# A change to a kernel

A Trainium2 kernel in Tile. Each change is traced through the code before it is run; then its result is given, and at the end why.

## The reference

~~~python
import numpy as np
import jax
import jax.numpy as jnp
def _softmax(x, axis=-1):
    return jax.nn.softmax(x, axis=axis)
def _gelu(x):
    return jax.nn.gelu(x, approximate=True)
def _silu(x):
    return jax.nn.silu(x)
def _sigmoid(x):
    return jax.nn.sigmoid(x)
def _layernorm(x, axis=-1, eps=1e-05):
    m = jnp.mean(x, axis=axis, keepdims=True)
    v = jnp.var(x, axis=axis, keepdims=True)
    return (x - m) / jnp.sqrt(v + eps)
def _scatter_add(tgt, idx, src, axis=0):
    return tgt.at[idx].add(src)
def _segment_sum(src, seg, n):
    return jax.ops.segment_sum(src, seg, n)
kernel_name = 'mk_xattn_seq_d1_seqx_r4_088bf2'
def setup_inputs(seed: int=0):
    np.random.seed(seed)
    _w = jnp.asarray
    def _rec_inputs():
        import jax
        import jax.numpy as jnp
        _rk = jax.random.key(seed)
        x = -0.000719 + 1.001 * jax.random.normal(jax.random.fold_in(_rk, 1), (8, 112, 320), jnp.float32)
        _lenS = 112 - jax.random.randint(jax.random.fold_in(_rk, 7), (8,), 0, max(1, 112 // 4) + 1, jnp.int32)
        _lenS2 = 375 - jax.random.randint(jax.random.fold_in(_rk, 8), (8,), 0, max(1, 375 // 4) + 1, jnp.int32)
        _ctx_2048P = jax.random.normal(jax.random.fold_in(_rk, 11), (8, 16, 512), jnp.float32)
        _ctx_2048c = jax.random.dirichlet(jax.random.fold_in(_rk, 511), 0.3 * jnp.ones((16,), jnp.float32), (8, 375))
        _ctx_2048t = jnp.einsum('bsk,bkd->bsd', _ctx_2048c, _ctx_2048P)
        _ctx_2048t = _ctx_2048t * jax.lax.rsqrt(jnp.mean(jnp.square(_ctx_2048t)) + 1e-12) * 0.953939
        ctx_2048 = 0.00257118 + 0.99863 * (_ctx_2048t + 0.3 * jax.random.normal(jax.random.fold_in(_rk, 611), (8, 375, 512), jnp.float32))
        fside_S_0 = jax.random.uniform(jax.random.fold_in(_rk, 12), (112,), jnp.float32, 0.0, 0.999706)
        return (x, ctx_2048, fside_S_0)
    x, ctx_2048, fside_S_0 = _rec_inputs()
    def _L0_xattn_setup():
        import jax, jax.numpy as jnp
        import numpy as np
        HEADS = 20
        NUM_TOKENS = 4
        IP_SCALE = 1.0
        SEM_SCALE = 0.5
        RESCALE = 1.0
        EPS = 1e-12
        def _l2norm(x, axis=-1):
            n = jnp.sqrt(jnp.sum(x * x, axis=axis, keepdims=True))
            return x / jnp.maximum(n, EPS)
        key = jax.random.key(seed)
        ks = jax.random.split(key, 10)
        B, S, C = (2, 256, 320)
        T, E = (81, 512)
        inp = {'hidden_states': jax.random.normal(ks[0], (B, S, C), jnp.float32), 'encoder_hidden_states': jax.random.normal(ks[1], (B, T, E), jnp.float32), 'spatial_mask': jax.random.uniform(ks[2], (S,), jnp.float32), 'W_q': jax.random.normal(ks[3], (C, C), jnp.float32) * C ** (-0.5), 'W_k': jax.random.normal(ks[4], (E, C), jnp.float32) * E ** (-0.5), 'W_v': jax.random.normal(ks[5], (E, C), jnp.float32) * E ** (-0.5), 'W_k_ip': jax.random.normal(ks[6], (E, C), jnp.float32) * E ** (-0.5), 'W_v_ip': jax.random.normal(ks[7], (E, C), jnp.float32) * E ** (-0.5), 'W_out': jax.random.normal(ks[8], (C, C), jnp.float32) * C ** (-0.5), 'b_out': jnp.zeros((C,), jnp.float32)}
        return inp
    _L0_xattn_all = _L0_xattn_setup()
    _L0_xattn_in = {k: v for k, v in _L0_xattn_all.items() if k in ('W_q', 'W_k', 'W_v', 'W_k_ip', 'W_v_ip', 'W_out', 'b_out')}
    del _L0_xattn_all
    return {'x': x, 'ctx_2048': ctx_2048, 'fside_S_0': fside_S_0, 'L0_xattn_W_q': _L0_xattn_in['W_q'], 'L0_xattn_W_k': _L0_xattn_in['W_k'], 'L0_xattn_W_v': _L0_xattn_in['W_v'], 'L0_xattn_W_k_ip': _L0_xattn_in['W_k_ip'], 'L0_xattn_W_v_ip': _L0_xattn_in['W_v_ip'], 'L0_xattn_W_out': _L0_xattn_in['W_out'], 'L0_xattn_b_out': _L0_xattn_in['b_out']}
def reference(x, ctx_2048, fside_S_0, L0_xattn_W_q, L0_xattn_W_k, L0_xattn_W_v, L0_xattn_W_k_ip, L0_xattn_W_v_ip, L0_xattn_W_out, L0_xattn_b_out):
    import jax
    import jax.numpy as jnp
    def _L0_xattn_ref(hidden_states, encoder_hidden_states, spatial_mask, W_q, W_k, W_v, W_k_ip, W_v_ip, W_out, b_out):
        import jax, jax.numpy as jnp
        import numpy as np
        HEADS = 20
        NUM_TOKENS = 4
        IP_SCALE = 1.0
        SEM_SCALE = 0.5
        RESCALE = 1.0
        EPS = 1e-12
        def _l2norm(x, axis=-1):
            n = jnp.sqrt(jnp.sum(x * x, axis=axis, keepdims=True))
            return x / jnp.maximum(n, EPS)
        B, S, C = hidden_states.shape
        H = HEADS
        Dh = C // H
        attn_scale = Dh ** (-0.5)
        residual = hidden_states
        text_ehs = encoder_hidden_states[:, :-NUM_TOKENS]
        ip_ehs = encoder_hidden_states[:, -NUM_TOKENS:]
        def heads(x):
            return x.reshape(B, -1, H, Dh).transpose(0, 2, 1, 3)
        q = heads(hidden_states @ W_q)
        k_t = heads(text_ehs @ W_k)
        v_t = heads(text_ehs @ W_v)
        scores_t = jnp.einsum('bhsd,bhtd->bhst', q, k_t) * attn_scale
        probs_t = jax.nn.softmax(scores_t, axis=-1)
        text_out = jnp.einsum('bhst,bhtd->bhsd', probs_t, v_t)
        text_out = text_out.transpose(0, 2, 1, 3).reshape(B, S, C)
        k_ip = heads(ip_ehs @ W_k_ip)
        v_ip = heads(ip_ehs @ W_v_ip)
        attn_scores = jnp.einsum('bhsd,bhnd->bhsn', q, k_ip) * attn_scale
        qsem = jnp.einsum('bhst,bte->bhse', probs_t, text_ehs)
        qsem = _l2norm(qsem)
        ip_n = _l2norm(ip_ehs)
        sem = jnp.einsum('bhse,bne->bhsn', qsem, ip_n)
        sem = jax.lax.stop_gradient(sem)
        fused = attn_scores + SEM_SCALE * sem
        probs_ip = jax.nn.softmax(fused, axis=-1)
        probs_ip = probs_ip * spatial_mask[None, None, :, None]
        ip_out = jnp.einsum('bhsn,bhnd->bhsd', probs_ip, v_ip)
        ip_out = ip_out.transpose(0, 2, 1, 3).reshape(B, S, C)
        out = text_out + IP_SCALE * ip_out
        out = out @ W_out + b_out
        out = out + residual
        return out / RESCALE
    x = _L0_xattn_ref(x, ctx_2048, fside_S_0, L0_xattn_W_q, L0_xattn_W_k, L0_xattn_W_v, L0_xattn_W_k_ip, L0_xattn_W_v_ip, L0_xattn_W_out, L0_xattn_b_out)
    return x
_drawn_inputs = setup_inputs
def setup_inputs(seed=0):
    import zlib
    import numpy as np
    out = dict(_drawn_inputs(seed))
    spreads = {'L0_xattn_b_out': (0.0, 0.1)}
    factors = {}
    for name, (base, spread) in spreads.items():
        noise = np.random.default_rng([zlib.crc32(name.encode()), seed]).standard_normal(out[name].shape)
        drawn = base * np.exp(spread * noise) if base else spread * noise
        out[name] = jnp.asarray(drawn.astype(out[name].dtype))
    for name, factor in factors.items():
        out[name] = (out[name] * factor).astype(out[name].dtype)
    return out
~~~

## The kernel

This version passes the check below. Parts that the changes do not touch are left out, as marked.

~~~python
from contextlib import ExitStack
import concourse.bass as bass
import concourse.tile as tile
from concourse import mybir
from concourse.masks import make_identity
from concourse._compat import with_exitstack
F32 = mybir.dt.float32
AF = mybir.ActivationFunctionType
ALU = mybir.AluOpType
AX = mybir.AxisListType
HEADS = 20
NIP = 4
SEM_SCALE = 0.5
EPS = 1e-12
@with_exitstack
def kernel_body(
    ctx: ExitStack,
    tc: tile.TileContext,
    x: bass.AP,
    ehs: bass.AP,
    smask: bass.AP,
    w_q: bass.AP,
# ... lines 23 to 29 left out
):
    nc = tc.nc
    P = 128
    B, S, C = x.shape
    T, E = ehs.shape[1:]
    H = HEADS
    D = C // H
    TT = T - NIP
    NT = (T + P - 1) // P
    TP = NT * P
    NE = E // P
    HC = P // D
    NC = (C + P - 1) // P
    CP = NC * P
    FULL = C // P
    REST = C - FULL * P
    RG = 32
    HN = H * NIP
    VW = NIP + 1 + D
    UW = TT + VW
    UV = UW - D
    SCALE = D ** -0.5
    N = B * NIP
    GROUP = 4
    NG = H // GROUP
    BLK = TP // RG
    QN = P // RG
    WC = [UW - c * P for c in range(NT)]
    GCOL = [sum(WC[:c]) for c in range(NT + 1)]
    GW = GCOL[NT]
    UCOL = QN * GW
    assert (H, D, NC, NT, P) == (20, 16, 3, 3, 128) and RG == 2 * D
    groups = [[i * HC + 2 * a + r for a in range(GROUP)] for i in range(2) for r in range(2)]
    groups.append([2 * HC + a for a in range(GROUP)])
    const = ctx.enter_context(tc.tile_pool(name="const", bufs=1))
    io = ctx.enter_context(tc.tile_pool(name="io", bufs=2))
    work = ctx.enter_context(tc.tile_pool(name="work", bufs=2))
    small = ctx.enter_context(tc.tile_pool(name="small", bufs=3))
    dram = ctx.enter_context(tc.tile_pool(name="dram", bufs=2, space=bass.MemoryType.DRAM))
    ps_qd = ctx.enter_context(tc.tile_pool(name="ps_qd", bufs=4, space=bass.MemoryType.PSUM))
    ps_sc = ctx.enter_context(tc.tile_pool(name="ps_sc", bufs=2, space=bass.MemoryType.PSUM))
    ps_mm = ctx.enter_context(tc.tile_pool(name="ps_mm", bufs=2, space=bass.MemoryType.PSUM))
    def bank(name, spare=False):
        if spare:
            return ps_sc.tile([P, 512], F32, tag="sc", name=name)
        return ps_mm.tile([P, 512], F32, tag="mm", name=name)
# ... lines 76 to 79 left out
    x_sb = const.tile([S, B, C], F32, tag="x_sb", name="x_sb")
    wq_sb = const.tile([P, NC, CP], F32, tag="wq_sb", name="wq_sb")
    wk_sb = const.tile([P, NE, CP], F32, tag="wk_sb", name="wk_sb")
    wv_sb = const.tile([P, NE, C + REST], F32, tag="wv_sb", name="wv_sb")
    wip = work.tile([P, UCOL], F32, tag="u", name="wip")
    wkip_sb = wip[:, : NE * CP].rearrange("p (e f) -> p e f", f=CP)
    wvip_sb = wip[:, NE * CP : NE * (CP + C)].rearrange("p (e f) -> p e f", f=C)
    wo_sb = const.tile([P, NC, C], F32, tag="wo_sb", name="wo_sb")
    ip_sb = const.tile([N, E], F32, tag="ip_sb", name="ip_sb")
    sm_sb = const.tile([S, 1], F32, tag="sm_sb", name="sm_sb")
    bias_sb = const.tile([S, C], F32, tag="bias_sb", name="bias_sb")
    def load_channels(eng, t, w):
        eng.dma_start(t[:, :FULL, :C], w[: FULL * P, :].rearrange("(i p) f -> p i f", p=P))
        eng.dma_start(t[:REST, FULL, :C], w[FULL * P :, :])
    def load_embed(eng, t, w):
        eng.dma_start(t[:, :, :C], w.rearrange("(e p) f -> p e f", p=P))
    def spread(eng, t):
        v = t[:, :, FULL * P :].rearrange("p k (a r d) -> p k a r d", r=2, d=D)
        for a in (3, 2, 1):
            eng.tensor_copy(v[:, :, a, 0, :], v[:, :, a // 2, a % 2, :])
        eng.memset(v[:, :, :, 1, :], 0.0)
    def load_ctx(b):
        ct = io.tile([P, NT, E], F32, tag="ct", name=f"ct_{b}")
        for c in range(NT):
            rows = min(P, T - c * P)
            some = rows - rows % 16
            nc.sync.dma_start(ct[:some, c, :], ehs[b, c * P : c * P + some, :])
            if some < rows:
                nc.sync.dma_start(ct[some:rows, c, :], ehs[b, c * P + some : c * P + rows, :])
        return ct
    loaded = {0: load_ctx(0)}
    nc.scalar.dma_start(ip_sb, ehs[:, TT:, :])
    wv_in = work.tile([P, BLK, P], F32, tag="xgT", name="wv_in")
# ... lines 113 to 118 left out
    ident = const.tile([P, P], F32, tag="ident", name="ident")
    make_identity(nc, ident)
    nc.gpsimd.memset(wq_sb[REST:, FULL, :], 0.0)
    half = const.tile([P, P], F32, tag="half", name="half")
# ... lines 123 to 125 left out
    hmask = const.tile([P, HC], F32, tag="hmask", name="hmask")
# ... lines 127 to 130 left out
    emask = const.tile([P, 2], F32, tag="emask", name="emask")
# ... lines 132 to 134 left out
    ug = const.tile([P, GCOL[NT]], F32, tag="ug", name="ug")
# ... lines 136 to 138 left out
    NX = 2
    x_ring = []
    for i in range(NX):
        xt = const.tile([P, QN, TP], F32, tag=f"xg_{i}", name=f"xg_{i}")
        nc.gpsimd.memset(xt, 0.0)
        x_ring.append(xt)
    attn_ring = []
    for i in range(2):
        attn_ring.append(const.tile([S, CP], F32, tag=f"attn_{i}", name=f"attn_{i}"))
    k3 = const.tile([P, NT, GROUP, 2, D], F32, tag="k3", name="k3")
    def more_constants():
        nc.gpsimd.memset(k3[:, :, :, 1, :], 0.0)
        nc.gpsimd.memset(wo_sb[REST:, FULL, :], 0.0)
        for at in attn_ring:
            nc.gpsimd.memset(at[:, C:], 0.0)
    ipT = const.tile([P, NE, N], F32, tag="ipT", name="ipT")
    ipnT = const.tile([P, NE, N], F32, tag="ipnT", name="ipnT")
    kipb = const.tile([P, NC, B, HC, NIP], F32, tag="kipb", name="kipb")
    vipd = dram.tile([N, C], F32, tag="vipd", name="vipd", bufs=1)
    def order_values():
        wv_by = wv_sb[:, :, :C].rearrange("p e (a g d) -> p e a g d", g=NG, d=D)
        for i in range(FULL):
            nc.vector.tensor_copy(
                wv_by[:, :, :, 2 * i : 2 * i + 2, :],
                wv_in[:, :, i * P : (i + 1) * P].rearrange("p e (a r d) -> p e a r d", r=2, d=D),
            )
        nc.vector.tensor_copy(
            wv_by[:, :, :, 2 * FULL, :],
            wv_in[:, :, FULL * P :].rearrange("p e (a d) -> p e a d", d=D),
        )
    def normalised_prompts():
        sq = work.tile([N, E], F32, tag="ipn", name="ipsq", bufs=1)
        ss = small.tile([N, 1], F32, tag="ipss", name="ipss", bufs=1)
        nc.vector.tensor_tensor_reduce(
            out=sq, in0=ip_sb, in1=ip_sb, scale=1.0, scalar=0.0, op0=ALU.mult, op1=ALU.add,
            accum_out=ss,
        )
        nc.vector.tensor_scalar_max(ss, ss, EPS * EPS)
        rn = small.tile([N, 1], F32, tag="iprn", name="iprn", bufs=1)
        nc.scalar.activation(rn, ss, AF.Sqrt)
        nc.vector.reciprocal(rn, rn)
        ipn = work.tile([N, E], F32, tag="ipn", name="ipn", bufs=1)
        nc.vector.tensor_scalar(ipn, ip_sb, rn, 0.5, op0=ALU.mult, op1=ALU.mult)
        yield
        for src, dst, n in ((ipn, ipnT, "n"), (ip_sb, ipT, "r")):
            ps = bank(f"ps_ipT{n}")
            for e in range(NE):
                nc.tensor.transpose(
                    ps[:, e * N : (e + 1) * N], src[:, e * P : (e + 1) * P], ident[:N, :N]
                )
            nc.vector.tensor_copy(
                dst, ps[:, : NE * N].rearrange("p (e n) -> p e n", n=N)
            )
        yield
    def prompt_projections():
        spread(nc.gpsimd, wkip_sb)
        for i in range(NC):
# ... lines 196 to 204 left out
            kip = work.tile([P, N], F32, tag="kip", name=f"kip_{i}")
# ... lines 206 to 213 left out
        ps = bank("ps_vip")
# ... lines 215 to 218 left out
        vip = work.tile([N, C], F32, tag="vip", name="vip", bufs=1)
# ... lines 220 to 225 left out
    def project_queries(bs):
        n = len(bs)
        xT = work.tile([P, NC, 2 * S], F32, tag="xT", name=f"xT_{bs[0]}", bufs=1)
        qT = work.tile([P, NC, 2 * S], F32, tag="qT", name=f"qT_{bs[0]}", bufs=2)
        qm = work.tile([P, NC, 2, 2 * S], F32, tag="qm", name=f"qm_{bs[0]}", bufs=2)
        for j, b in enumerate(bs):
            queries[b] = (qT, qm, j)
        nc.gpsimd.memset(xT[REST:, FULL, :], 0.0)
        for i in range(NC):
            cn = min(P, C - i * P)
            if bs[0] == 0:
                ps = ps_qd.tile([P, 512], F32, tag="qd", name=f"ps_x_0_{i}")
            else:
                ps = bank(f"ps_x_{bs[0]}_{i}", spare=bs[0] > 1 and i > 0)
            for j, b in enumerate(bs):
                nc.tensor.transpose(
                    ps[:cn, j * S : (j + 1) * S], x_sb[:, b, i * P : i * P + cn], ident[:S, :S]
                )
            nc.scalar.copy(xT[:cn, i, : n * S], ps[:cn, : n * S])
            yield
        for i in range(NC):
            ps = bank(f"ps_q_{bs[0]}_{i}")
            for j in range(NC):
                nc.tensor.matmul(
                    ps[:, : n * S],
                    wq_sb[:, j, i * P : (i + 1) * P],
                    xT[:, j, : n * S],
                    start=(j == 0),
                    stop=(j == NC - 1),
                )
            for r in range(2 if i < FULL else 1):
                nc.vector.tensor_scalar_mul(
                    qm[:, i, r, : n * S], ps[:, : n * S], emask[:, r : r + 1]
                )
            nc.scalar.copy(qT[:, i, : n * S], ps[:, : n * S])
            yield
    st = {}
    def load_next(b):
        if 2 <= b < B:
            loaded[b] = load_ctx(b)
    def begin(b):
        s = st[b] = dict(ct=loaded.pop(b))
        s["ctxT"] = work.tile([P, NE, TP], F32, tag="ctxT", name=f"ctxT_{b}")
        nc.gpsimd.memset(s["ctxT"][:, :, T:], 0.0)
        s["kT"] = work.tile([P, NC, TT], F32, tag="kT", name=f"kT_{b}")
        s["vext"] = work.tile([P, NT, C + REST], F32, tag="vext", name=f"vext_{b}", bufs=1)
        s["k3"] = k3
        s["vd"] = dram.tile([TP, C], F32, tag="vd", name=f"vd_{b}")
        s["u"] = work.tile([P, UCOL], F32, tag="u", name=f"u_{b}")
        s["vr"] = work.tile([P, BLK, NG, D], F32, tag="vr", name=f"vr_{b}")
        s["ipl"] = work.tile([S, H, NIP], F32, tag="ipl", name=f"ipl_{b}")
        s["ss"] = work.tile([S, H], F32, tag="ss", name=f"ss_{b}")
        s["pvs"] = work.tile([S, H, VW], F32, tag="pvs", name=f"pvs_{b}")
        s["vip"] = work.tile([S, NIP, H, D], F32, tag="vipb", name=f"vip_{b}")
    def region(b, c):
        u = st[b]["u"].rearrange("p (q w) -> p q w", w=GW)
        return u[:, :, GCOL[c] : GCOL[c + 1]]
    def transposed_context(b):
        begin(b)
        s = st[b]
        ct, ctxT = s["ct"], s["ctxT"]
        for c in range(NT):
            rows = min(P, TT - c * P)
            ps = bank(f"ps_c_{b}_{c}", spare=b > 1 and c > 0)
            for e in range(NE):
                nc.tensor.transpose(
                    ps[:, e * P : e * P + rows],
                    ct[:rows, c, e * P : (e + 1) * P],
                    ident[:rows, :rows],
                )
            o = ctxT[:, :, c * P : c * P + rows]
            i = ps.rearrange("p (e t) -> p e t", t=P)[:, :, :rows]
            if c % 2 and b < 1:
                nc.vector.tensor_copy(o, i)
            else:
                nc.scalar.copy(o, i)
            yield
    def awake(n, end=False):
        if end:
            ps = ps_qd.tile([P, 512], F32, tag="qd", name=f"ps_w_{n}")
        else:
            ps = bank(f"ps_w_{n}", spare=True)
        for _ in range(n):
            nc.tensor.matmul(ps[:, :P], ident, ident, start=True, stop=True)
    def first_gram():
        ctxT = st[0]["ctxT"]
        banks = []
        for c in range(NT):
            banks.append(ps_qd.tile([P, 512], F32, tag="qd", name=f"ps_g_0_{c}"))
            if c == NT - 1:
                nc.gpsimd.tensor_copy(ctxT[:, :, TT:T], ipnT[:, :, :NIP])
            c0, c1 = c * P, min(c * P + P, T)
            for r in range(c + 1):
                for e in range(NE):
                    nc.tensor.matmul(
                        banks[r][:, c0 - r * P : c1 - r * P],
                        ctxT[:, e, r * P : (r + 1) * P],
                        ctxT[:, e, c0:c1],
                        start=(e == 0),
                        stop=(e == NE - 1),
                    )
                if c == NT - 1:
                    doubled(banks[r], r)
                yield
    def doubled(ps, c):
        t0 = c * P
        k = min(P, TT - t0)
        g = ug[:, GCOL[c] : GCOL[c] + T - t0]
        nc.scalar.mul(g, ps[:, : T - t0], 2.0)
        nc.gpsimd.tensor_tensor(g[:, :k], g[:, :k], half[:, :k], ALU.mult)
    def gram(b):
        ctxT = st[b]["ctxT"]
        nc.gpsimd.tensor_copy(ctxT[:, :, TT:T], ipnT[:, :, b * NIP : (b + 1) * NIP])
        for c in range(NT):
            t0 = c * P
            ps = bank(f"ps_g_{b}_{c}")
            for e in range(NE):
                nc.tensor.matmul(
                    ps[:, : T - t0],
                    ctxT[:, e, t0 : t0 + P],
                    ctxT[:, e, t0:T],
                    start=(e == 0),
                    stop=(e == NE - 1),
                )
            doubled(ps, c)
            yield
    def gram_to_groups(b, blocks):
        for q in blocks:
            for a in range(GROUP):
                nc.sync.dma_start(
                    st[b]["u"][a * RG : (a + 1) * RG, q * GW : (q + 1) * GW],
                    ug[q * RG : (q + 1) * RG, :],
                )
    def keys(b):
        s = st[b]
        for i in range(NC):
            ps = bank(f"ps_k_{b}_{i}")
            if 0 < b < B - 1 and i == FULL:
                for c in range(NT):
                    rows = min(P, TT - c * P)
                    nc.tensor.transpose(
                        ps[:, c * P : c * P + rows],
                        s["k3"][:rows, c].rearrange("p a r d -> p (a r d)"),
                        ident[:rows, :rows],
                    )
                nc.scalar.copy(s["kT"][:, i, :], ps[:, :TT])
                yield
                return
            for e in range(NE):
                nc.tensor.matmul(
                    ps[:, :TT],
                    wk_sb[:, e, i * P : (i + 1) * P],
                    s["ctxT"][:, e, :TT],
                    start=(e == 0),
                    stop=(e == NE - 1),
                )
            nc.scalar.copy(s["kT"][:, i, :], ps[:, :TT])
            yield
    def values(b):
        s = st[b]
        ctxT, vext = s["ctxT"], s["vext"]
        w = C + REST if 0 < b < B - 1 else C
        for c in range(NT):
            ps = bank(f"ps_v_{b}_{c}")
            for e in range(NE):
                nc.tensor.matmul(
                    ps[:, :w],
                    ctxT[:, e, c * P : (c + 1) * P],
                    wv_sb[:, e, :w],
                    start=(e == 0),
                    stop=(e == NE - 1),
                )
            nc.scalar.copy(vext[:, c, :w], ps[:, :w])
            if w > C and c == NT - 1:
                nc.gpsimd.tensor_copy(
                    s["k3"][:, :, :, 0, :],
                    vext[:, :, C:].rearrange("p c (a d) -> p c a d", d=D),
                )
            yield
    def values_to_dram(b, eng, c0=0, c1=NT):
        eng.dma_start(
            st[b]["vd"][c0 * P : c1 * P].rearrange("(c p) x -> p c x", p=P),
            st[b]["vext"][:, c0:c1, :C],
        )
    def values_to_groups(b):
        s = st[b]
        w = NG * D
        for a in range(GROUP):
            nc.sync.dma_start(
                s["vr"][a * RG : (a + 1) * RG].rearrange("p j g d -> p j (g d)"),
                s["vd"][:, a * w : (a + 1) * w].rearrange("(j i) x -> i j x", i=RG),
            )
    def prompt_values(b):
        nc.sync.dma_start(
            st[b]["vip"].rearrange("p n h d -> p (n h d)"),
            vipd[b * NIP : (b + 1) * NIP, :].rearrange("n c -> (n c)").partition_broadcast(S),
        )
    def placed(b, g):
        s = st[b]
        for c in range(NT):
            nc.gpsimd.tensor_copy(
                region(b, c)[:, :, UV - c * P :], s["vr"][:, c * QN : (c + 1) * QN, g, :]
            )
    def prompt_logits(b):
        s = st[b]
        qT, _, j = queries[b]
        ps = bank(f"ps_ip_{b}", spare=b == B - 1)
        for i in range(NC):
            heads = slice(0, HC, 1) if i < FULL else slice(0, HC, 2)
            hn = min(HC, H - i * HC)
            nc.tensor.matmul(
                ps[:S, i * HC * NIP : (i * HC + hn) * NIP],
                qT[:, i, j * S : (j + 1) * S],
                kipb[:, i, b, heads, :],
                start=True,
                stop=True,
            )
        nc.scalar.copy(s["ipl"], ps[:S, :HN].rearrange("p (h n) -> p h n", n=NIP))
        yield
    def scores(b, g, a, early=False):
        s = st[b]
        _, qm, j = queries[b]
        i, r = g // 2, g % 2
        if early and (g + a // 2) % 2:
            ps = ps_qd.tile([P, 512], F32, tag="qd", name=f"ps_s_{b}_{g}_{a}")
        elif b == B - 1 and g > 1 and a < 2:
            ps = bank(f"ps_s_{b}_{g}_{a}")
        else:
            ps = ps_sc.tile([P, 512], F32, tag="sc", name=f"ps_s_{b}_{g}_{a}")
        nc.tensor.matmul(
            ps[:S, :TT],
            qm[a * RG : (a + 1) * RG, i, r, j * S : (j + 1) * S],
            s["kT"][a * RG : (a + 1) * RG, i, :],
            start=True,
            stop=True,
        )
        s["sc", g, a] = ps
    def probabilities(b, g, a):
        s = st[b]
        ps = s.pop(("sc", g, a))
        nmx = small.tile([S, 1], F32, tag="nmx", name=f"nmx_{b}_{g}_{a}", bufs=4)
        nc.vector.tensor_reduce(nmx, ps[:S, :TT], AX.X, ALU.max, negate=True)
        if ("p", g) not in s:
            s["p", g] = work.tile([S, GROUP, TT], F32, tag="p", name=f"p_{b}_{g}", bufs=3)
        p = s["p", g][:, a, :]
        nc.scalar.activation(p, ps[:S, :TT], AF.Exp, bias=nmx)
        xg = x_ring[(b * NG + g) % NX]
        nc.sync.dma_start(
            xg[a * RG : a * RG + S // QN, :, :TT], p
        )
    def transposed(b, g):
        xg = x_ring[(b * NG + g) % NX]
        xT = work.tile([P, BLK, P], F32, tag="xgT", name=f"xgT_{b}_{g}")
        nc.vector.transpose(
            xT.rearrange("p j (k q) -> p q j k", q=QN),
            xg.rearrange("p q (j k) -> p q j k", k=RG),
        )
        st[b]["xT", g] = xT
    def multiplied(b, g):
        s = st[b]
        xT = s.pop(("xT", g))
        banks = []
        for a in range(GROUP):
            if b == B - 1 and (g, a // 2) in ((NG - 2, 0), (NG - 1, 1)):
                banks.append(bank(f"ps_qd_{b}_{g}_{a}"))
            else:
                banks.append(ps_qd.tile([P, 512], F32, tag="qd", name=f"ps_qd_{b}_{g}_{a}"))
        for j in range(BLK):
            c, q = j // QN, j % QN
            for a in range(GROUP):
                nc.tensor.matmul(
                    banks[a][:S, j * RG : UW],
                    xT[a * RG : (a + 1) * RG, j, :S],
                    region(b, c)[a * RG : (a + 1) * RG, q, q * RG :],
                    start=(j == 0),
                    stop=(j == BLK - 1),
                )
            yield
        s["qd", g] = banks
    def value_sums(b, g):
        s = st[b]
        for h, ps in zip(groups[g], s["qd", g]):
            nc.scalar.copy(s["pvs"][:, h, :], ps[:S, TT:UW])
    def shared(b, g):
        s = st[b]
        some = list(enumerate(zip(groups[g], s["qd", g])))[:2]
        if b == B - 1:
            t = work.tile([P, NE, TP], F32, tag="ctxT", name=f"shared_{b}_{g}")
            prods = [t[:S, a, :TT] for a, _ in some]
        else:
            t = work.tile([S, NIP, H, D], F32, tag="wv", name=f"shared_{b}_{g}", bufs=1)
            prods = [t.rearrange("p n h d -> p (n h d)")[:, a * TP : a * TP + TT] for a, _ in some]
        p = s["p", g]
        for a, (h, ps) in some:
            nc.scalar.copy(prods[a], ps[:S, :TT])
        yield
        for a, _ in some:
            nc.gpsimd.tensor_tensor(prods[a], prods[a], p[:, a, :], ALU.mult)
        yield
        for a, (h, _) in some:
            nc.scalar.activation(prods[a], prods[a], AF.Copy, accum_out=s["ss"][:, h : h + 1])
        yield
    def reduced(b, g, a0=0):
        s = st[b]
        for a, (h, ps) in list(enumerate(zip(groups[g], s.pop(("qd", g)))))[a0:]:
            junk = small.tile([S, TT], F32, tag="junk", name=f"junk_{b}_{h}", bufs=1)
            nc.vector.tensor_tensor_reduce(
                out=junk,
                in0=ps[:S, :TT],
                in1=s["p", g][:, a, :],
                scale=1.0,
                scalar=0.0,
                op0=ALU.mult,
                op1=ALU.add,
                accum_out=s["ss"][:, h : h + 1],
            )
        del s["p", g]
    def finish(b, heads=(0, H), eng=None, late=False, table=None):
        s = st[b]
        eng = eng or nc.gpsimd
        h0, h1 = heads
        n = h1 - h0
        part = slice(h0, h1)
        def sm(name):
            return small.tile([S, H], F32, tag=name, name=f"{name}_{b}_{h0}", bufs=1)[:, :n]
        def sm4(name):
            return small.tile([S, H, NIP], F32, tag=name, name=f"{name}_{b}_{h0}", bufs=1)[:, :n]
        def over_ip(t):
            return t.unsqueeze(2).to_broadcast([S, n, NIP])
        pvs = s["pvs"][:, part]
        if not late:
            if b == B - 1:
                s["xb"] = work.tile([P, NE, TP], F32, tag="ctxT", name=f"xb_{b}")[:S, 0, :C]
            else:
                s["xb"] = work.tile([S, C], F32, tag="xb", name=f"xb_{b}", bufs=1)
            nc.gpsimd.tensor_tensor(s["xb"], x_sb[:, b, :], bias_sb, ALU.add)
# ... lines 562 to 570 left out
        nc.vector.reciprocal(zr, z)
        attn = attn_ring[b % 2]
        ah = attn[:, :C].rearrange("p (h d) -> p h d", d=D)[:, part]
        eng.tensor_tensor(
            ah, pvs[:, :, NIP + 1 :], zr.unsqueeze(2).to_broadcast([S, n, D]), ALU.mult
        )
        yield
        nc.vector.reciprocal(rn, rn)
        fu = sm4("fu")
        nc.vector.tensor_tensor(fu, pvs[:, :, :NIP], over_ip(rn), ALU.mult)
        nc.vector.scalar_tensor_tensor(fu, fu, SEM_SCALE, s["ipl"][:, part], ALU.mult, ALU.add)
        mx = sm("mx")
        nc.vector.tensor_reduce(mx, fu, AX.X, ALU.max)
        nc.vector.tensor_tensor(fu, fu, over_ip(mx), ALU.subtract)
        yield
        ex = sm4("ex")
        nc.scalar.activation(ex, fu, AF.Exp)
        if table:
            nc.scalar.preload_act_table(table)
        yield
        sx = sm("sx")
        nc.vector.tensor_reduce(sx, ex, AX.X, ALU.add)
        rx = sm("rx")
        nc.vector.reciprocal(rx, sx)
        w = sm4("w")
        nc.vector.scalar_tensor_tensor(w, ex, sm_sb, over_ip(rx), ALU.mult, ALU.mult)
        yield
        wv = work.tile([S, NIP, H, D], F32, tag="wv", name=f"wv_{b}_{h0}", bufs=1)[:, :, :n]
        eng.tensor_tensor(
            wv,
            s["vip"][:, :, part],
            w.rearrange("p h n -> p n h").unsqueeze(3).to_broadcast([S, NIP, n, D]),
            ALU.mult,
        )
        if late:
            ips = small.tile([S, GROUP, D], F32, tag="ips", name=f"ips_{b}", bufs=1)
            nc.vector.tensor_reduce(ips, wv.rearrange("p n h d -> p h d n"), AX.X, ALU.add)
            nc.vector.tensor_tensor(ah, ah, ips, ALU.add)
        else:
            eng.tensor_tensor(wv[:, :2], wv[:, :2], wv[:, 2:], ALU.add)
            eng.tensor_tensor(ah, ah, wv[:, 0], ALU.add)
            eng.tensor_tensor(ah, ah, wv[:, 1], ALU.add)
        yield
        i0, i1 = h0 * D // P, -(-h1 * D // P)
        ps = bank(f"ps_a_{b}_{h0}", spare=True)
        for i in range(i0, i1):
            nc.tensor.transpose(
                ps[:, i * S : (i + 1) * S], attn[:, i * P : (i + 1) * P], ident[:S, :S]
            )
        aT = work.tile([P, NC, S], F32, tag="aT", name=f"aT_{b}_{h0}")
        nc.scalar.copy(
            aT[:, i0:i1], ps[:, i0 * S : i1 * S].rearrange("p (i s) -> p i s", s=S)
        )
        yield
        if not late:
            s["o"] = bank(f"ps_o_{b}", spare=b >= B - 2)
        ps = s["o"]
        for i in range(i0, i1):
            nc.tensor.matmul(
                ps[:S, :C], aT[:, i, :], wo_sb[:, i, :], start=(i == 0), stop=(i == NC - 1)
            )
        if h1 < H:
            yield
            return
        yield
        ob = work.tile([S, C], F32, tag="ob", name=f"ob_{b}", bufs=1)
        nc.vector.tensor_tensor(ob, ps[:S, :C], s["xb"], ALU.add)
        yield
        nc.sync.dma_start(out[b], ob)
        del st[b]
        yield
    def drain(*gens):
        for gen in gens:
            for _ in gen:
                pass
    LEAD = 2
    steps = [(b, g) for b in range(B) for g in range(NG)]
    gens = {}
    def run(key, make, pieces=1):
        if key not in gens:
            gens[key] = make()
        for _ in range(pieces):
            next(gens[key], None)
    def between(b, g):
        nb = b + 1
        new = nb < B
        first = [bs for bs in pairs if bs[0] == (nb if b == 0 else nb + 1)]
        rest = [bs for bs in pairs if bs[0] == nb]
        if g == 0:
            if new:
                run(("g", nb), lambda: gram(nb), 3)
            if b == 0:
                run(("pp",), prompt_projections, NC + 1)
            if b > 0 and new:
                run(("f", b - 1), lambda: finish(b - 1))
        if g == 1:
            if new:
                run(("v", nb), lambda: values(nb), 2)
            for bs in first if b == 0 else ():
                run(("q", bs[0]), lambda: project_queries(bs), 3)
        if g == 2 and new:
            run(("v", nb), None)
            run(("k", nb), lambda: keys(nb))
            for bs in first if b == 0 else ():
                run(("q", bs[0]), None)
        if g == 2 and b > 0 and new:
            run(("f", b - 1), None, 2)
        if g == 3:
            if new:
                run(("k", nb), None, 1)
            for bs in first if b > 0 else ():
                run(("q", bs[0]), lambda: project_queries(bs), 3)
            run(("t", b), lambda: prompt_logits(b))
            if nb < B - 1:
                run(("k", nb), None, 1)
            if b > 0 and new:
                run(("f", b - 1), None)
            for bs in rest:
                run(("q", bs[0]), None)
        if g == 4:
            if nb + 1 < B:
                run(("c", nb + 1), lambda: transposed_context(nb + 1))
            if b > 0 and new:
                run(("f", b - 1), None, 2)
            if nb + 1 < B:
                run(("c", nb + 1), None, 2)
            for bs in (first if b > 0 else []) + rest:
                run(("q", bs[0]), None)
    prompts = normalised_prompts()
    context = transposed_context(0)
    products = first_gram()
    next(prompts)
    awake(4)
    next(context)
    awake(3)
    next(context)
    next(products)
    next(prompts)
    next(context)
    order_values()
    drain(products)
    gram_to_groups(0, range(QN))
    run(("v", 0), lambda: values(0))
    run(("q", 0), lambda: project_queries(pairs[0]), 3)
    run(("v", 0), None, 2)
    values_to_dram(0, nc.scalar)
# ... lines 717 to 723 left out
        scores(0, 0, a, early=True)
# ... lines 725 to 728 left out
        scores(0, 1, a, early=True)
# ... lines 730 to 744 left out
    for n, (b, g) in enumerate(steps[:-NG]):
        coming = steps[n + LEAD]
        for j, _ in enumerate(multiplied(b, g)):
# ... lines 748 to 762 left out
        if n == len(steps) - NG - 1:
            sums = shared(b, g)
            next(sums)
            reduced(b, g, 2)
        else:
            reduced(b, g)
        placed(*steps[n + 1])
        if g == 0 and b > 1:
            run(("f", b - 2), None)
        if g == 0:
            load_next(b + 2)
        elif g == 1:
            gram_to_groups(b + 1, (1,))
        elif g == 3:
            values_to_groups(b + 1)
        if g == 1 and b == 0:
            run(("pp",), None)
        if g == NG - 1:
            prompt_values(b)
        between(b, g)
        if g == 1:
            values_to_dram(b + 1, nc.sync, 0, 2)
        if g == 2:
            values_to_dram(b + 1, nc.sync, 2)
    ctx.enter_context(
        tc.manual_schedule(
            engines=engines | {mybir.EngineType.Activation, mybir.EngineType.Pool}
        )
    )
    next(sums)
    b = B - 1
    before = ("f", b - 1)
    for g in range(NG):
        coming = g + LEAD if g + LEAD < NG else None
        for j, _ in enumerate(multiplied(b, g)):
            for a in {0: (2, 3), 1: (0, 1)}.get(j, ()) if coming else ():
                scores(b, coming, a)
                probabilities(b, coming, a)
            if j != 2:
                continue
            drain(sums)
            if g == 2:
                run(before, lambda: finish(b - 1))
            if g == 3:
                nc.scalar.preload_act_table(AF.Sqrt)
            if g + 1 < NG:
                transposed(b, g + 1)
            if g == 2:
                run(before, None)
            if g == 3:
                run(before, None)
        value_sums(b, g)
        if g < LEAD + 1:
            sums = shared(b, g)
            next(sums)
            reduced(b, g, 2)
        else:
            reduced(b, g)
        if g + 1 < NG:
            placed(b, g + 1)
        if g < LEAD + 1:
            next(sums)
        if g == 0:
            run(("k", b), None)
            run(("f", b - 2), None)
        if g == 1:
            prompt_values(b)
        if g == 2:
            run(before, None, 2)
        between(b, g)
        if g == 3:
            run(before, None)
            first = finish(b, (0, FULL * HC), table=AF.Sqrt)
            for _ in range(6):
                next(first)
    last = finish(b, (FULL * HC, H), nc.vector, late=True)
    run(before, None, 2)
    awake(11, end=True)
    for _ in range(3):
        next(last)
    run(before, None)
    next(first)
    next(last)
    next(first)
    run(before, None)
    drain(first)
    drain(last)
_INS = [
    "x",
# ... lines 852 to 861 left out
_OUTS = [((8, 112, 320), "float32")]
def kernel(**inputs):
# ... lines 864 to 870 left out
    for name in _INS:
        a = _np.ascontiguousarray(inputs[name])
        arrays[f"in_{name}_dram"] = a
        args.append(
            nc.dram_tensor(
# ... lines 876 to 878 left out
    for i, (shape, dtype) in enumerate(_OUTS):
        dt = _mybir.dt.from_np(_np.dtype(dtype))
        args.append(nc.dram_tensor(f"out_{i}_dram", shape, dt, kind="ExternalOutput").ap())
# ... lines 882 to 887 left out
~~~

## The check

Each version is built for the chip and then run in the instruction-level simulator with its race detector on. The run must end, and the outputs must be finite and agree with the reference within bounds. A version can fail by a data race, a semaphore race, a deadlock, NaN or inf, wrong values, a read of memory that it has not written, or a refusal by the build. The simulator fills memory that was never written with NaN and refuses most reads of bytes that still belong to an earlier tile. Tile gives a tile its slot at its first write; tiles of one tag take their slots in the order in which the code first writes them, while other ready work may be reordered; a deadlock over slots is found when the kernel is built.

## Change 1, to the kernel above

~~~diff
--- before.py
+++ after.py
@@ -155,6 +155,7 @@
     ipnT = const.tile([P, NE, N], F32, tag="ipnT", name="ipnT")
     kipb = const.tile([P, NC, B, HC, NIP], F32, tag="kipb", name="kipb")
     vipd = dram.tile([N, C], F32, tag="vipd", name="vipd", bufs=1)
+    vipx = dram.tile([2, H, NIP, C], F32, tag="vipx", name="vipx", bufs=1)
     def order_values():
         wv_by = wv_sb[:, :, :C].rearrange("p e (a g d) -> p e a g d", g=NG, d=D)
         for i in range(FULL):
@@ -360,7 +361,7 @@
         s = st[b]
         for i in range(NC):
             ps = bank(f"ps_k_{b}_{i}")
-            if 0 < b < B - 1 and i == FULL:
+            if b > 0 and i == FULL:
                 for c in range(NT):
                     rows = min(P, TT - c * P)
                     nc.tensor.transpose(
@@ -384,7 +385,7 @@
     def values(b):
         s = st[b]
         ctxT, vext = s["ctxT"], s["vext"]
-        w = C + REST if 0 < b < B - 1 else C
+        w = C + REST if b > 0 else C
         for c in range(NT):
             ps = bank(f"ps_v_{b}_{c}")
             for e in range(NE):
@@ -420,6 +421,31 @@
             st[b]["vip"].rearrange("p n h d -> p (n h d)"),
             vipd[b * NIP : (b + 1) * NIP, :].rearrange("n c -> (n c)").partition_broadcast(S),
         )
+    def prompt_values_by_head():
+        nc.sync.dma_start(
+            vipx,
+            vipd[N - 2 * NIP :, :]
+            .rearrange("(b n) c -> b n c", n=NIP)
+            .unsqueeze(1)
+            .to_broadcast([2, H, NIP, C]),
+        )
+    def load_prompt_values_by_head():
+        bd = io.tile([P, NT, E], F32, tag="ct", name="bd")[:HN, :2, :CP]
+        nc.sync.dma_start(bd[:, :, :C], vipx.rearrange("b h n c -> (h n) b c"))
+        return bd
+    def own_channels(bd):
+        nc.gpsimd.memset(bd[:, :, C:], 0.0)
+        v = bd[:, :, :C].rearrange("p b (h d) -> p b h d", d=D)
+        for sign, base in ((1, 0), (-1, NIP - 1)):
+            nc.gpsimd.affine_select(
+                out=v,
+                in_=v,
+                compare_op=ALU.is_ge,
+                fill=0.0,
+                base=base,
+                pattern=[[0, 2], [-sign * NIP, H], [0, D]],
+                channel_multiplier=sign,
+            )
     def placed(b, g):
         s = st[b]
         for c in range(NT):
@@ -429,7 +455,7 @@
     def prompt_logits(b):
         s = st[b]
         qT, _, j = queries[b]
-        ps = bank(f"ps_ip_{b}", spare=b == B - 1)
+        ps = bank(f"ps_ip_{b}")
         for i in range(NC):
             heads = slice(0, HC, 1) if i < FULL else slice(0, HC, 2)
             hn = min(HC, H - i * HC)
@@ -442,15 +468,13 @@
             )
         nc.scalar.copy(s["ipl"], ps[:S, :HN].rearrange("p (h n) -> p h n", n=NIP))
         yield
-    def scores(b, g, a, early=False):
+    def scores(b, g, a, early=False, ps=None):
         s = st[b]
         _, qm, j = queries[b]
         i, r = g // 2, g % 2
         if early and (g + a // 2) % 2:
             ps = ps_qd.tile([P, 512], F32, tag="qd", name=f"ps_s_{b}_{g}_{a}")
-        elif b == B - 1 and g > 1 and a < 2:
-            ps = bank(f"ps_s_{b}_{g}_{a}")
-        else:
+        elif ps is None:
             ps = ps_sc.tile([P, 512], F32, tag="sc", name=f"ps_s_{b}_{g}_{a}")
         nc.tensor.matmul(
             ps[:S, :TT],
@@ -486,8 +510,8 @@
         xT = s.pop(("xT", g))
         banks = []
         for a in range(GROUP):
-            if b == B - 1 and (g, a // 2) in ((NG - 2, 0), (NG - 1, 1)):
-                banks.append(bank(f"ps_qd_{b}_{g}_{a}"))
+            if b == B - 1 and (g, a // 2) in ((1, 0), (2, 1), (3, 1), (4, 1)):
+                banks.append(bank(f"ps_qd_{b}_{g}_{a}", spare=g == 3))
             else:
                 banks.append(ps_qd.tile([P, 512], F32, tag="qd", name=f"ps_qd_{b}_{g}_{a}"))
         for j in range(BLK):
@@ -502,21 +526,19 @@
                 )
             yield
         s["qd", g] = banks
-    def value_sums(b, g):
-        s = st[b]
-        for h, ps in zip(groups[g], s["qd", g]):
+    def value_sums(b, g, a0=0):
+        s = st[b]
+        for h, ps in list(zip(groups[g], s["qd", g]))[a0:]:
             nc.scalar.copy(s["pvs"][:, h, :], ps[:S, TT:UW])
     def shared(b, g):
         s = st[b]
         some = list(enumerate(zip(groups[g], s["qd", g])))[:2]
-        if b == B - 1:
-            t = work.tile([P, NE, TP], F32, tag="ctxT", name=f"shared_{b}_{g}")
-            prods = [t[:S, a, :TT] for a, _ in some]
-        else:
-            t = work.tile([S, NIP, H, D], F32, tag="wv", name=f"shared_{b}_{g}", bufs=1)
-            prods = [t.rearrange("p n h d -> p (n h d)")[:, a * TP : a * TP + TT] for a, _ in some]
+        t = work.tile([P, NE, TP], F32, tag="ctxT", name=f"shared_{b}_{g}")
+        prods = [t[:S, a, :TT] for a, _ in some]
         p = s["p", g]
         for a, (h, ps) in some:
+            if b == B - 1:
+                nc.scalar.copy(s["pvs"][:, h, :], ps[:S, TT:UW])
             nc.scalar.copy(prods[a], ps[:S, :TT])
         yield
         for a, _ in some:
@@ -540,7 +562,7 @@
                 accum_out=s["ss"][:, h : h + 1],
             )
         del s["p", g]
-    def finish(b, heads=(0, H), eng=None, late=False, table=None):
+    def finish(b, heads=(0, H), eng=None, late=False, bd=None):
         s = st[b]
         eng = eng or nc.gpsimd
         h0, h1 = heads
@@ -585,8 +607,6 @@
         yield
         ex = sm4("ex")
         nc.scalar.activation(ex, fu, AF.Exp)
-        if table:
-            nc.scalar.preload_act_table(table)
         yield
         sx = sm("sx")
         nc.vector.tensor_reduce(sx, ex, AX.X, ALU.add)
@@ -595,6 +615,53 @@
         w = sm4("w")
         nc.vector.scalar_tensor_tensor(w, ex, sm_sb, over_ip(rx), ALU.mult, ALU.mult)
         yield
+        i0, i1 = h0 * D // P, -(-h1 * D // P)
+        if bd is not None:
+            ps = ps_qd.tile([P, 512], F32, tag="qd", name=f"ps_wT_{b}")
+            nc.tensor.transpose(
+                ps[: n * NIP, :S], w.rearrange("s h n -> s (h n)"), ident[:S, :S]
+            )
+            wT = work.tile([P, NE, TP], F32, tag="ctxT", name=f"wT_{b}")[:, 0, :S]
+            nc.scalar.copy(wT[: n * NIP], ps[: n * NIP, :S])
+            yield
+            ps = bank(f"ps_a_{b}_{h0}")
+            for i in range(i0, i1):
+                o = ps[:, i * S : (i + 1) * S]
+                nc.tensor.matmul(
+                    o, attn[:, i * P : (i + 1) * P], ident[:S, :S], start=True, stop=False
+                )
+                nc.tensor.matmul(
+                    o,
+                    bd[: n * NIP, i * P : (i + 1) * P],
+                    wT[: n * NIP],
+                    start=False,
+                    stop=True,
+                )
+            aT = work.tile([P, NC, S], F32, tag="aT", name=f"aT_{b}_{h0}")
+            nc.scalar.copy(
+                aT[:, i0:i1], ps[:, i0 * S : i1 * S].rearrange("p (i s) -> p i s", s=S)
+            )
+            yield
+            s["o"] = bank(f"ps_o_{b}", spare=True)
+            for i in range(i0, i1):
+                nc.tensor.matmul(
+                    s["o"][:S, :C], aT[:, i, :], wo_sb[:, i, :], start=(i == 0), stop=(i == NC - 1)
+                )
+            if h1 < H:
+                yield
+                return
+            yield
+        else:
+            yield from prompt_sums_and_projection(
+                b, s, eng, part, n, h0, h1, i0, i1, w, attn, ah, late
+            )
+        ob = work.tile([S, C], F32, tag="ob", name=f"ob_{b}", bufs=1)
+        nc.vector.tensor_tensor(ob, s["o"][:S, :C], s["xb"], ALU.add)
+        yield
+        nc.sync.dma_start(out[b], ob)
+        del st[b]
+        yield
+    def prompt_sums_and_projection(b, s, eng, part, n, h0, h1, i0, i1, w, attn, ah, late):
         wv = work.tile([S, NIP, H, D], F32, tag="wv", name=f"wv_{b}_{h0}", bufs=1)[:, :, :n]
         eng.tensor_tensor(
             wv,
@@ -611,7 +678,6 @@
             eng.tensor_tensor(ah, ah, wv[:, 0], ALU.add)
             eng.tensor_tensor(ah, ah, wv[:, 1], ALU.add)
         yield
-        i0, i1 = h0 * D // P, -(-h1 * D // P)
         ps = bank(f"ps_a_{b}_{h0}", spare=True)
         for i in range(i0, i1):
             nc.tensor.transpose(
@@ -623,21 +689,12 @@
         )
         yield
         if not late:
-            s["o"] = bank(f"ps_o_{b}", spare=b >= B - 2)
+            s["o"] = bank(f"ps_o_{b}")
         ps = s["o"]
         for i in range(i0, i1):
             nc.tensor.matmul(
                 ps[:S, :C], aT[:, i, :], wo_sb[:, i, :], start=(i == 0), stop=(i == NC - 1)
             )
-        if h1 < H:
-            yield
-            return
-        yield
-        ob = work.tile([S, C], F32, tag="ob", name=f"ob_{b}", bufs=1)
-        nc.vector.tensor_tensor(ob, ps[:S, :C], s["xb"], ALU.add)
-        yield
-        nc.sync.dma_start(out[b], ob)
-        del st[b]
         yield
     def drain(*gens):
         for gen in gens:
@@ -680,8 +737,9 @@
                 run(("k", nb), None, 1)
             for bs in first if b > 0 else ():
                 run(("q", bs[0]), lambda: project_queries(bs), 3)
-            run(("t", b), lambda: prompt_logits(b))
-            if nb < B - 1:
+            if new:
+                run(("t", b), lambda: prompt_logits(b))
+            if new:
                 run(("k", nb), None, 1)
             if b > 0 and new:
                 run(("f", b - 1), None)
@@ -696,6 +754,8 @@
                 run(("c", nb + 1), None, 2)
             for bs in (first if b > 0 else []) + rest:
                 run(("q", bs[0]), None)
+            if nb == B - 1:
+                run(("t", nb), lambda: prompt_logits(nb))
     prompts = normalised_prompts()
     context = transposed_context(0)
     products = first_gram()
@@ -777,7 +837,11 @@
             values_to_groups(b + 1)
         if g == 1 and b == 0:
             run(("pp",), None)
-        if g == NG - 1:
+        if (b, g) == (B - 3, 1):
+            prompt_values_by_head()
+        if (b, g) == (B - 2, 1):
+            bd = load_prompt_values_by_head()
+        if g == NG - 1 and b < B - 2:
             prompt_values(b)
         between(b, g)
         if g == 1:
@@ -792,58 +856,73 @@
     next(sums)
     b = B - 1
     before = ("f", b - 1)
+    places = {0: {0: (2, 3), 1: (0, 1)}, 1: {0: (2, 3), 2: (0, 1)}, 2: {0: (2, 3), 2: (0, 1)}}
     for g in range(NG):
-        coming = g + LEAD if g + LEAD < NG else None
+        own = {}
+        for a in (0, 1) if g in places else ():
+            if g == 0:
+                own[a] = bank(f"ps_s_{b}_{g + LEAD}_{a}")
+            elif g == 2:
+                own[a] = ps_qd.tile([P, 512], F32, tag="qd", name=f"ps_s_{b}_{g + LEAD}_{a}")
         for j, _ in enumerate(multiplied(b, g)):
-            for a in {0: (2, 3), 1: (0, 1)}.get(j, ()) if coming else ():
-                scores(b, coming, a)
-                probabilities(b, coming, a)
+            for a in places.get(g, {}).get(j, ()):
+                if g == 1 and a < 2:
+                    own[a] = ps_qd.tile([P, 512], F32, tag="qd", name=f"ps_s_{b}_{g + LEAD}_{a}")
+                scores(b, g + LEAD, a, ps=own.get(a))
+                probabilities(b, g + LEAD, a)
             if j != 2:
                 continue
             drain(sums)
             if g == 2:
-                run(before, lambda: finish(b - 1))
-            if g == 3:
-                nc.scalar.preload_act_table(AF.Sqrt)
+                run(before, lambda: finish(b - 1, bd=bd[:, 0]))
             if g + 1 < NG:
                 transposed(b, g + 1)
-            if g == 2:
-                run(before, None)
             if g == 3:
-                run(before, None)
-        value_sums(b, g)
-        if g < LEAD + 1:
+                run(before, None, 2)
+                nc.scalar.preload_act_table(AF.Sqrt)
+        if g <= LEAD:
             sums = shared(b, g)
             next(sums)
+            value_sums(b, g, 2)
             reduced(b, g, 2)
         else:
+            value_sums(b, g)
+            if g == NG - 1:
+                run(before, None)
+                next(first)
+                run(before, None)
+                nc.scalar.preload_act_table(AF.Sqrt)
+                run(before, None)
             reduced(b, g)
         if g + 1 < NG:
             placed(b, g + 1)
-        if g < LEAD + 1:
+        if g <= LEAD:
             next(sums)
         if g == 0:
-            run(("k", b), None)
             run(("f", b - 2), None)
         if g == 1:
             prompt_values(b)
+            own_channels(bd)
         if g == 2:
-            run(before, None, 2)
-        between(b, g)
+            run(before, None)
         if g == 3:
+            first = finish(b, (0, FULL * HC), bd=bd[:, 1])
+            next(first)
+            next(first)
             run(before, None)
-            first = finish(b, (0, FULL * HC), table=AF.Sqrt)
-            for _ in range(6):
-                next(first)
+            next(first)
     last = finish(b, (FULL * HC, H), nc.vector, late=True)
-    run(before, None, 2)
-    awake(11, end=True)
-    for _ in range(3):
-        next(last)
-    run(before, None)
+    next(last)
     next(first)
     next(last)
+    awake(3, end=True)
     next(first)
+    for _ in range(2):
+        next(last)
+    for _ in range(2):
+        next(first)
+    for _ in range(4):
+        next(last)
     run(before, None)
     drain(first)
     drain(last)
~~~

### Trace

1. Hunks in order. Constants: B=8, S=112, C=320, FULL=2, NC=3, HN=80, CP=384, NG=5, HC=8, N=32.
- New DRAM tile `vipx` [2,20,4,320], bufs=1.
- `keys`: the `k3` transpose path now covers b=7; an "mm" bank.
- `values`: w=384 for b=7; `vext`, `k3`.
- New `prompt_values_by_head` (`vipd` to `vipx`), `load_prompt_values_by_head` (`bd`, tag "ct"), `own_channels` (GpSimd on `bd`).
- `prompt_logits(7)` moves from "sc" to "mm".
- `scores` accepts a bank; `multiplied(7,g)` takes "mm" at g=1,2,4 and "sc" at g=3.
- `value_sums` gets `a0`; `shared` always uses tag "ctxT" and copies `pvs` for b=7.
- `finish`: `table` removed; `bd` path with a "qd" bank, `wT` ("ctxT"), "mm", `aT`, and `s["o"]` in "sc"; `ob` and the output DMA stay in `finish`.
- `prompt_sums_and_projection`: old path, `ps_o` always "mm", the `h1 < H` return gone.
- `between`: third key piece at g=3 for nb=7; logits of 7 at (6,4).
- Main loop: `vipx` at (5,1), `bd` at (6,1), `prompt_values(6)` dropped.
- Last loop and tail reordered.

2. Is the `vipx` DMA legal? Source is `vipd[24:]`, shape [2,4,320], broadcast over H with step 0; the destination names each element once. The Trainium skill, DMA: Bandwidth & Descriptors, states that a source may repeat and that DMAs without cast may issue from SP. Both are fp32 DRAM. The write of `vipd` lies in `prompt_projections`, lines left out; its last piece runs at (0,1), well before (5,1).

3. Does `bd` get a "ct" slot? `io` has bufs=2. `load_next(b+2)` loads `ct_7` at (5,0), read by `transposed_context(7)` at (5,4). `ct_6` was read at (4,4). `bd` is written at (6,1) and takes a slot whose readers were all issued earlier. `load_next(8)` does nothing. The destination `[:80,:2,:320]` has partitions in dim 0, and the source `(h n)` merges adjacent dims.

4. Is `bd` right and fully written before use? `own_channels` runs at (7,1), first matmul read at (7,4). Sign 1 keeps p − 4h ≥ 0; sign −1 keeps 3 − p + 4h ≥ 0, so row p = 4h+n keeps only head h's 16 channels. Columns 320:384 are memset, matching i=2 reads 256:384. For b=6, rows 0:80 meet `wT[:80]`, ordered "(h n)" by `w.rearrange("s h n -> s (h n)")`. For `first` (heads 0..16) rows 0:64, columns 0:256. The product gives Σₙ vip[n,c]·w[s,h,n]. All operands start at partition 0 in SBUF.

5. Do the new accumulation groups collide in `ps_a`? Per i, `start=True` then `start=False, stop=True` on columns i·112..(i+1)·112. The Trainium skill, PSUM — Partial Sum Buffer, warns that a `first_mm` clears the bank's bits but not data. Group i closes before group i+1 opens, so finished sums survive. For `ps_o_7`, `first` writes i=0,1 and `last` i=2 with `start=False`; the tile stays live between, so no other start touches that bank.

6. Is `kT` of b=7 complete in time? `values(7)` pieces run at (6,1)×2 and (6,2), writing `k3` at c=2; `keys(7)` pieces at (6,2), (6,3), (6,3). The i=2 slice is read by scores g=4 at (7,2). The removed `run(("k", b), None)` is replaced. `prompt_logits(7)` at (6,4) needs `queries[7]`; the definition of `pairs` is left out, and scores (7,0) at (6,3) already need the first chunk, i=0, of these queries.

7. Pieces of `finish` with `bd`. One yield is assumed in left-out lines 562–570, consistent with the old six `next(first)` ending at the `wv` sums. P1 start, P2 `ah`, P3 `fu`, P4 `ex`, P5 `w`, P6 `wT`, P7 `aT`, P8 `o`, P9 `ob`, P10 DMA. Before (b=6): P1 g2 j2, P2 end g2, P3–4 g3 j2, P5 end g3, P6, P7, P8 in g4, P9 tail, P10 after. First: P1, P2, then before P5, then P3 at end g3; P4 in g4. Tail: L1, F5, L2, F6, L3, L4, F7, F8, L5–L8.

8. Small tags with bufs=1: does a later write wait on a later read? `fu`: first P3 follows before P4's read. `ex`: F4 follows before P5. `w`: F5 follows before P6; L5 follows F6. `fu` L3 follows F4; `ex` L4 follows F5. L1 and L2 rewrite the left-out tags after F3 has read `rn` and F2 `zr`. `ss` for heads of g=2 finishes by `drain(sums)` at g3 j2, and g=3's by `reduced`, both ahead of first P1.

9. Tag "ctxT", two slots, in write order: shared_6_4 (ctxT_6 is long read; ctxT_7 last read at (6,3)), shared_7_0, 7_1, 7_2, xb_7, wT_6, wT_7. shared_7_0 is drained at g1 j2, 7_1 at g2 j2, 7_2 at g3 j2. xb_7 at end g3 holds one slot to the final `ob`. wT_6 takes the other, read at before P7; wT_7 follows at F6. No wait points forward.

10. "qd", four slots, in first-write order. g0: four banks. g1: a=2,3, then scores (3,0),(3,1) at j2, needing all of g0 freed by `shared`, `value_sums`, `reduced`, all earlier. g2: a=0,1 at j0, scores (4,0),(4,1) at j2; the `own` tiles are created early but written at j2. Live then: g1's a=2,3 were freed at end g1. g3: a=0,1. g4: a=0,1, then ps_wT_6 with g3's freed, `awake`, ps_wT_7. At most four are live at each write.

11. "mm", two slots. ps_ip_7 at (6,4) is copied at once. ps_o_5 is written at (6,4), sixth plus earlier pieces, and freed by `run(("f", b - 2))` at end g0. At g0 j1 `own[0]` and `own[1]` both need "mm" while ps_o_5 might hold one. Count for finish(5), old path: pieces at (6,0) 1, (6,2) 2, (6,3) 1, (6,4) 2, totalling six through the `wv` sums; left-out lines 748–762 may add more. The old code ran one piece for b−2 in the main loop at g==0 and others unseen, so the count cannot be closed from printed lines.

12. Step 11 refined: old finish has ten pieces, six printed in `between`, one at g==0; three sit in left-out lines. If the end-g0 run is P10, the DMA, ps_o_5 is free by j1; if P9 or P8, it matters. Old code put no "mm" scores at g0? It did: `g > 1 and a < 2` with coming=2 at g0 j1 took two "mm" banks, at the same position. The demand is unchanged by the diff.

13. Later "mm": g1 a=0,1 after the scores are read; g2 a=2,3 after shared(7,1) copies; g4 a=2,3 after `reduced(b,2,2)`. In g4, before P7 `ps_a_6` needs "mm" while g4's a=2,3 are live. Their last readers are in `reduced(b, g)`, issued after. `reduced` runs on VectorE and needs only the banks and `p`. Between them: P7 on PE and its ScalarE copy, P8 on PE; no VectorE instruction from P7 or P8. F4 is ScalarE, before P7's copy. VectorE reaches `reduced` freely; `junk` is free. PE waits but no cycle forms.

14. "sc": g3 a=2,3 freed by `reduced` at end g3. ps_o_6 at g4 holds one until before P9. F8 takes ps_o_7, the other. L7 `ps_a_7_16` has `spare=True` and needs a third "sc" slot; ps_o_6 is freed only by `ob_6`, issued by `run(before)` after four `next(last)`. L5, L6, L7, L8: L7 transposes on PE wait for the slot. `ob_6` on VectorE follows L5, L6, which need no PE result beyond earlier work. L7's copy is ScalarE; L8 is PE. `ob_6` runs, frees the slot. `ob_7` follows DMA P10? `drain(last)` writes `ob_7` (bufs=1), yet `out[6]` DMA P10 is never issued: the runs of `before` total 1+1+2+1+3+1 = 9.

15. Consequence, given ten pieces. The old code ran `before` 1+1+2+1+1+2+1+1 = 10, confirming ten for the old path, which also has ten: P1–P5, sums, `aT`, `o`, `ob`, DMA. The `bd` path also has ten, but the new code gives nine. `nc.sync.dma_start(out[6], ob)` is never emitted.

16. Weighing. No slot cycle was found; the certain fault is that `out[6]` is never written. Unwritten memory holds NaN in the simulator, so the output is expected to be non-finite in batch 6.

Verdict before the run: it produces NaN or inf (chance of passing: 4 in 100).

### Result

The version produced NaN or inf.

~~~text
output 0 (8, 112, 320): relative error nan (under 2e-2 is asked for); farthest at (6, 0, 0): nan for 0.0504036545753479; 35840 of 286720 elements are not finite
~~~

## Trying a fix

Step 15 found it: nine pieces of `finish(6)` are run and likely ten exist, so `out[6]` is never stored. Hence (6, 0, 0), and 35840 = 112 x 320, one whole batch. The final `run(before, None)` must also take the store piece, ahead of `ob_7`.

~~~diff
--- before.py
+++ after.py
@@ -924,5 +924,5 @@
     for _ in range(4):
         next(last)
-    run(before, None)
+    run(before, None, 2)
     drain(first)
     drain(last)
~~~

The tail now emits `ob_6` and then its DMA, before `drain(last)` writes `ob_7` into the single `ob` slot. That write waits for a DMA already issued, so no cycle arises, and an eleventh piece would be harmless. The failing run was built and ended, which speaks for the slots. The NaN could still hide wrong values elsewhere, such as in the `bd` products, though recounting their rows and columns shows none. Chance of passing: 94 in 100.

The patched version passed the check.

The passing run confirms that ten pulls reach the store and that `out[6]` is now written; it was not run on a chip. The patch cures the fault and gives up nothing of the change. Its second pull rests on a count that includes a left-out yield. "an eleventh piece would be harmless" is false: with eleven pieces the tenth pull would stop before the store. `first` and `last` are drained, so no other place needs it.

## Why change 1 failed

The rule comes from the code: `run` advances a generator by one `yield` per piece, a piece that is never pulled emits no instructions, and here nothing objects. The original kernel was protected by its ten pulls of `before`. A chip would be harmed too: no instruction writes `out[6]`, so it would keep its earlier contents (not run).

The trace in hindsight. Steps 14 and 15 decided it. Step 7's "P10 after" is false: `run(before, None)` in the tail is the last pull, so no pull of P10 follows, as steps 14 and 15 then count.

Step 7 assumed a yield in the left-out start of `finish`. Step 15's ten old pulls only bound the pieces at ten or fewer, because `next(gens[key], None)` is silent past the end. The missing batch 6 settles the count at ten, and the patched version, with ten pulls, bears it out.

Step 11's placing of `ps_o_5` at (6,4) rested on left-out lines, as did step 12, step 2 (`vipd`) and step 6 (`pairs`). Step 11 is false where it says that `run(("f", b - 2))` at end g0 frees `ps_o_5`. That is the last pull of `finish(5)`, and `out[5]` is stored, so with ten pieces the ninth, whose `ob` reads the bank, was pulled earlier, in the main loop. The slot doubts of steps 9 to 14 are settled for the build: the failing version and the patched version both built and ran to the end.

To carry over. When a change reorders or removes the calls that advance a generator piece by piece, count the pulls of each generator against its yields and confirm that the piece holding the output DMA is reached. A short count that leaves out only the output DMA raises no build error.
